# A change to a kernel

A Trainium2 kernel in Tile. Each change is traced through the code before it is run; then its result is given, and at the end why.

## The reference

~~~python
import numpy as np
import jax
import jax.numpy as jnp
def _softmax(x, axis=-1):
    return jax.nn.softmax(x, axis=axis)
def _gelu(x):
    return jax.nn.gelu(x, approximate=True)
def _silu(x):
    return jax.nn.silu(x)
def _sigmoid(x):
    return jax.nn.sigmoid(x)
def _layernorm(x, axis=-1, eps=1e-5):
    m = jnp.mean(x, axis=axis, keepdims=True)
    v = jnp.var(x, axis=axis, keepdims=True)
    return (x - m) / jnp.sqrt(v + eps)
def _scatter_add(tgt, idx, src, axis=0):
    return tgt.at[idx].add(src)
def _segment_sum(src, seg, n):
    return jax.ops.segment_sum(src, seg, n)
kernel_name = 'mk_adj_preln_d2_adj_512_f6270d'
def setup_inputs(seed: int = 0):
    np.random.seed(seed)
    _w = jnp.asarray
    def _rec_inputs():
        import jax
        import jax.numpy as jnp
        _gk = jax.random.key(seed)
        x = -0.0002928 + 1 * jax.random.normal(jax.random.fold_in(_gk, 1), (4096, 512), jnp.float32)
        _a = jax.random.bernoulli(jax.random.fold_in(_gk, 2), 0.00390625, (4096, 4096))
        _a = jnp.logical_or(_a, jnp.swapaxes(_a, -1, -2))
        _a = jnp.logical_or(_a, jnp.eye(4096, dtype=bool))
        _af = _a.astype(jnp.float32)
        _af = _af * jax.random.uniform(jax.random.fold_in(_gk, 3), (4096, 4096), jnp.float32, 0.05, 1)
        adj = _af
        return x, adj
    x, adj = _rec_inputs()
    def _L0_gnn_setup():
        import jax, jax.numpy as jnp
        import numpy as np
        N = 8192
        DIN = 512
        DOUT = 512
        key = jax.random.key(seed)
        k1, k2, k3 = jax.random.split(key, 3)
        x = jax.random.normal(k1, (N, DIN), dtype=jnp.float32)
        adj = jax.random.uniform(k2, (N, N), dtype=jnp.float32)
        W = jax.random.normal(k3, (DIN, DOUT), dtype=jnp.float32) * (1.0 / np.sqrt(DIN))
        b = jnp.zeros((DOUT,), dtype=jnp.float32)
        return {'x': x, 'adj': adj, 'W': W, 'b': b}
    _L0_gnn_all = _L0_gnn_setup()
    _L0_gnn_in = {k: v for k, v in _L0_gnn_all.items() if k in ('W', 'b', )}
    del _L0_gnn_all
    def _L1_gnn_setup():
        import jax, jax.numpy as jnp
        import numpy as np
        ALPHA = 0.2
        NEG_INF = -1000000000000.0
        key = jax.random.key(seed)
        k1, k2, k3, k4, k5 = jax.random.split(key, 5)
        N, F = (4096, 512)
        inp = jax.random.normal(k1, (N, F), dtype=jnp.float32)
        adj = jax.random.randint(k2, (N, N), 0, 2).astype(jnp.float32)
        W = jax.random.normal(k3, (F, F), dtype=jnp.float32) * (1.414 / np.sqrt(F))
        a = jax.random.normal(k4, (2 * F, 1), dtype=jnp.float32) * 0.05
        wtrans = jax.random.normal(k5, (2 * F, F), dtype=jnp.float32) * (1.414 / np.sqrt(1.5 * F))
        return {'inp': inp, 'adj': adj, 'W': W, 'a': a, 'wtrans': wtrans}
    _L1_gnn_all = _L1_gnn_setup()
    _L1_gnn_in = {k: v for k, v in _L1_gnn_all.items() if k in ('W', 'a', 'wtrans', )}
    del _L1_gnn_all
    return {
        "x": x,
        "adj": adj,
        "L0_gnn_W": _L0_gnn_in["W"],
        "L0_gnn_b": _L0_gnn_in["b"],
        "L1_gnn_W": _L1_gnn_in["W"],
        "L1_gnn_a": _L1_gnn_in["a"],
        "L1_gnn_wtrans": _L1_gnn_in["wtrans"],
    }
def reference(x, adj, L0_gnn_W, L0_gnn_b, L1_gnn_W, L1_gnn_a, L1_gnn_wtrans):
    import jax
    import jax.numpy as jnp
    def _L0_gnn_ref(x, adj, W, b):
        import jax, jax.numpy as jnp
        import numpy as np
        N = 8192
        DIN = 512
        DOUT = 512
        rowsum = adj.sum(axis=1)
        d_inv_sqrt = jnp.where(rowsum > 0, rowsum ** (-0.5), 0.0)
        normalized_adj = d_inv_sqrt[:, None] * adj * d_inv_sqrt[None, :]
        support = normalized_adj @ x
        out = support @ W + b
        return jax.nn.relu(out)
    def _L1_gnn_ref(inp, adj, W, a, wtrans):
        import jax, jax.numpy as jnp
        import numpy as np
        ALPHA = 0.2
        NEG_INF = -1000000000000.0
        F_out = W.shape[1]
        h = inp @ W
        Wh1 = h @ a[:F_out, :]
        Wh2 = h @ a[F_out:, :]
        e = jax.nn.leaky_relu(Wh1 + Wh2.T, ALPHA)
        mask = adj > 0
        attention = jax.nn.softmax(jnp.where(mask, e, NEG_INF), axis=1)
        negative_attention = -jax.nn.softmax(jnp.where(mask, -e, NEG_INF), axis=1)
        h_prime = attention @ inp
        h_prime_negative = negative_attention @ inp
        h_prime_double = jnp.concatenate([h_prime, h_prime_negative], axis=1)
        new_h_prime = h_prime_double @ wtrans
        return jax.nn.elu(new_h_prime)
    h = jnp.maximum(_layernorm(x, axis=-1), 0.0)
    x = x + _L0_gnn_ref(h, adj, L0_gnn_W, L0_gnn_b)
    h = jnp.maximum(_layernorm(x, axis=-1), 0.0)
    x = x + _L1_gnn_ref(h, adj, L1_gnn_W, L1_gnn_a, L1_gnn_wtrans)
    return x
~~~

## The kernel

This version passes the check below. Parts that the changes do not touch are left out, as marked.

~~~python
from contextlib import ExitStack
from functools import partial
import concourse.bass as bass
import concourse.tile as tile
from concourse import bass_isa, mybir
from concourse._compat import with_exitstack
F32 = mybir.dt.float32
U8 = mybir.dt.uint8
U16 = mybir.dt.uint16
I32 = mybir.dt.int32
BF16 = mybir.dt.bfloat16
AF = mybir.ActivationFunctionType
# ... lines 13 to 16 left out
P = 128
IB = 512
GROUPS = ((28, 4), (16, 4), (20, 4), (0, 4), (4, 4), (8, 4), (12, 4), (26, 2), (24, 2))
PAIR0 = 16
# ... lines 21 to 28 left out
SB = 32
NE = 8
# ... lines 31 to 48 left out
):
    nc = tc.nc
    N, F = out.shape
    NJ, NB, NT, FC = N // P, N // IB, IB // P, F // P
    NP = NJ // 2
    QJ, QR = NJ // NE, N // NE + 1
    nm = {}
    run_max = {}
    with tc.tile_pool(name="inp", bufs=1) as inp_pool, tc.tile_pool(
        name="nm_even", bufs=1
    ) as nm_even, tc.tile_pool(name="nm_odd", bufs=1) as nm_odd, tc.tile_pool(
        name="ain1", bufs=2
    ) as ain, tc.tile_pool(name="mrow", bufs=1) as mrow, tc.tile_pool(
        name="q", bufs=2
    ) as qpool, tc.tile_pool(name="wt", bufs=1) as wt_pool, tc.tile_pool(
        name="rows", bufs=1
    ) as rows, tc.tile_pool(name="tmp", bufs=1) as tmp, tc.tile_pool(
        name="p", bufs=3
    ) as p_pool, tc.tile_pool(name="u", bufs=1) as u_pool, tc.tile_pool(
        name="work1", bufs=1
    ) as work, tc.tile_pool(name="small1", bufs=2) as small:
# ... lines 70 to 74 left out
        for j in range(NJ):
            h = inp_pool.tile([P, F], F32, tag=f"inp{j}", name=f"inp{j}")
            row = j // QJ * QR + j % QJ * P
# ... lines 78 to 97 left out
        row = {}
# ... lines 99 to 169 left out
        def finish1(b, u, rl0, total1):
            rl = (rl0, inverse_sums(b, 1, total1))
            for it in range(NT):
                j = b * NT + it
                x1 = work.tile([P, F], F32, tag="x1", name=f"x1_{j}")
                nc.gpsimd.dma_start(out=x1, in_=x1_dram[j])
                pg = [bank(f"o1_{j}_{g}") for g in range(2)]
                for g in range(2):
                    for c in range(FC):
                        nc.tensor.matmul(
                            pg[g],
                            u[g][:, c, it * P : (it + 1) * P],
                            wt_sb[:, g * FC + c, :],
                            start=c == 0,
                            stop=c == FC - 1,
                        )
                y = work.tile([P, F], F32, tag="y", name=f"y1_{j}", bufs=1)
                nc.vector.tensor_scalar(y, pg[0], rl[0][:, it : it + 1], None, ALU.mult)
                nc.vector.scalar_tensor_tensor(
                    y, pg[1], rl[1][:, it : it + 1], y, ALU.mult, ALU.add
                )
                e = work.tile([P, F], F32, tag="e", name=f"e{j}")
                nc.vector.tensor_scalar(e, y, 0.0, None, ALU.min)
                nc.scalar.activation(e, e, AF.Exp)
                nc.vector.scalar_tensor_tensor(y, y, 0.0, x1, ALU.max, ALU.add)
                nc.vector.scalar_tensor_tensor(e, e, -1.0, y, ALU.add, ALU.add)
                nc.gpsimd.dma_start(out=out[j * P : (j + 1) * P, :], in_=e)
        for jp in range(NP):
# ... lines 198 to 200 left out
        for b in range(NB):
            u, total, rl0 = {}, {}, None
            for g in range(2):
                acc = [bank(f"u{b}_{g}_{c}") for c in range(FC)]
                total[g] = small.tile([P, IB], F32, tag=f"tot{g}", name=f"tot{b}_{g}", bufs=1)
                for j in range(NJ):
                    step = g * NJ + j
# ... lines 208 to 250 left out
):
    nc = tc.nc
    N, F = x.shape
    NJ = N // P
    NP = NJ // 2
    FC = F // P
    RC = N // 4
    NR = N // RB
    NH = NR // 4
    EN = N // NE
    EJ = NJ // NE
    ER = EN + 1
# ... lines 263 to 269 left out
    late0, n_late = GROUPS[-1]
    tab0, tab1 = PAIR0 // TT, PAIR1 // TT
    NK = len(CAPS)
    OUTER, INNER = ENDS[0] * P, ENDS[1] * P
    sbuf = partial(tc.tile_pool, reuse_waits="tile")
    const = ctx.enter_context(sbuf(name="const", bufs=1))
    ps = ctx.enter_context(tc.tile_pool(name="ps", bufs=8, space=PSUM))
    dram = ctx.enter_context(tc.tile_pool(name="dram", bufs=1, space=DRAM))
    def bank(name):
        return ps.tile([P, 512], F32, tag="ps", name=name)
    ones = const.tile([P, P], F32, name="ones")
    nc.vector.memset(ones, 1.0)
    ident = const.tile([P, P], F32, name="ident")
    with sbuf(name="init", bufs=1) as init:
# ... lines 284 to 286 left out
        while n < P:
            nc.vector.tensor_scalar(column[:, n : 2 * n], column[:, :n], float(n), None, ALU.add)
            n *= 2
# ... lines 290 to 309 stand in the diff
    off = [const.tile([NH, NE, NK], I32, name=f"off{g}") for g in range(2)]
    idx = [const.tile([P, NH, STR // P], I32, name=f"idx{g}") for g in range(2)]
    count = const.tile([P, 2, NK], F32, name="count")
    bounds = const.tile([P, NK], F32, name="bounds")
    for k, c in enumerate(SORTED):
        nc.gpsimd.memset(bounds[:, k : k + 1], 0.5 - c)
    listed = const.tile([P, 2, NK], F32, name="listed")
    room = [const.tile([NH, 1], F32, name=f"room{g}") for g in range(2)]
    x1_dram = [dram.tile([P, F], F32, tag=f"x1d{j}", name=f"x1d{j}") for j in range(NJ)]
    table = [
        dram.tile([NE * ER, ROW], I32, tag=f"table{g}", name=f"table{g}") for g in range(NTAB)
# ... lines 321 to 323 left out
    lst_dram = [dram.tile([NH * STR, 1], F32, tag=f"ld{g}", name=f"ld{g}") for g in range(2)]
    def rows_of(g, e):
        return table[g][e * ER : e * ER + EN, :].rearrange("(k p) c -> p k c", p=P)
    def load_adj_t(pool, b, jp):
        at = pool.tile([P, 2, IB], F32, tag="ain", name=f"at{b}_{jp}")
# ... lines 329 to 375 left out
        rows = pool.tile([P, NH * STR // P], F32, tag="deal", name=f"deal{g}", bufs=1)
# ... lines 377 to 381 left out
    def turn_lists(g, rows, pin):
        turned = bank(f"deal_ps{g}")
# ... lines 384 to 444 left out
    def half_products(r, u, p, row, chunks, end=True, pin=False, begin=True):
# ... lines 446 to 470 left out
    def invert_sums(pool, r, cs, pin=False):
        rl = pool.tile([P, 1], F32, tag="rl", name=f"rl{r}")
        i = nc.vector.reciprocal(rl, cs[:, 0:1])
        if pin:
            tc.keep_in_program_order(i)
        nc.vector.tensor_tensor(rl, rl, sign, ALU.mult)
        return rl
    def turn_u(r, u, ut, pin=False):
        tp = ps.tile([P, FC, 2, 2, SB], F32, tag="ps", name=f"tp{r}")
        for c in range(FC):
            i = nc.tensor.transpose(
                tp[:, c].rearrange("p h g i -> p (h g i)"), u[:, c * P : (c + 1) * P], ident
            )
            if pin:
                tc.keep_in_program_order(i)
        for g in range(2):
            half = ut[:, g, :, (r % 2) * RB : (r % 2 + 1) * RB]
            nc.scalar.copy(half.rearrange("p c (h i) -> p c h i", h=2), tp[:, :, :, g, :])
    late_mask = ctx.enter_context(sbuf(name="late_mask", bufs=1, side="right"))
    late_m = late_mask.tile([P, EJ, TT * P], U8, name="late_m")
    with sbuf(name="y0", bufs=1) as y_pool, sbuf(name="wa", bufs=1) as wa_pool, sbuf(name="bits", bufs=4) as bits_pool, sbuf(name="small0", bufs=4) as small, ExitStack() as rest, ExitStack() as lists:
        list_pool = lists.enter_context(sbuf(name="list", bufs=1, side="right"))
        tally = [list_pool.tile([P, EN], I32, name=f"tally{g}") for g in range(2)]
        def list_tables(pool):
            rank = pool.tile([P, EN], F32, name="rank")
            nc.gpsimd.iota(
                rank,
                [[-1, EN]],
                base=EN,
                channel_multiplier=0,
# ... lines 501 to 511 stand in the diff
                [[0, 1]],
                base=0,
                channel_multiplier=STR,
                allow_small_or_imprecise_dtypes=True,
# ... lines 516 to 521 stand in the diff
        y_tiles = {}
        for k in (2, 1, 0):
            y_tiles[k] = y_pool.tile([P, Y_PARTS[k] * F], F32, tag=f"y{k}", name=f"y{k}")
        xs, hx_t, ars, parts, y0, xrs = {}, {}, {}, {}, {}, {}
        rrs, mvs, hxs, rss = {}, {}, {}, {}
        masks, marks = {}, {}
        def block_codes(g, b):
            if b == 0:
                codes[g] = code = make_pool.tile([P, EN], F32, tag="code", name=f"code{g}")
            else:
                keys[g] = code = make_pool.tile([P, EN], F32, tag="key", name=f"code_b{g}")
            bits = make_pool.tile([P, EN], I32, tag="flag16", name=f"flag16_{g}_{b}")
            one = nc.vector.tensor_scalar
            one(bits, tally[g], 63 << 12 * b, None, ALU.bitwise_and)
            one(code, bits, 0.0, None, ALU.is_gt)
            one(bits, tally[g], 63 << 12 * b + 6, None, ALU.bitwise_and)
            one(bits, bits, 0.0, 2.0, ALU.is_gt, ALU.mult)
            nc.vector.tensor_tensor(code, code, bits, ALU.add)
        def join_codes(g):
            both = make_pool.tile([P, EN], F32, tag="flag16", name=f"both{g}")
            op, code = nc.vector.tensor_tensor, codes[g]
            op(both, code, keys[g], ALU.min)
            nc.vector.tensor_scalar(both, both, 0.0, 16.0, ALU.is_gt, ALU.mult)
            nc.vector.scalar_tensor_tensor(code, keys[g], 4.0, code, ALU.mult, ALU.add)
# ... lines 546 to 572 left out
        def make_places(g):
# ... lines 574 to 588 left out
            one(at(begin, 3), at(begin, 3), float(FIRST), None, ALU.max)
            one(at(begin, 6), at(tot, 6), -1.0, float(LEN), ALU.mult, ALU.add)
            one(at(begin, 5), at(begin, 6), float(LEN - INNER), None, ALU.min)
            op(at(begin, 5), at(begin, 5), at(tot, 5), ALU.subtract)
            op(at(begin, 4), at(begin, 5), at(tot, 4), ALU.subtract)
            one(at(free, 0), at(begin, 2), -1.0, float(OUTER), ALU.mult, ALU.add)
            one(at(free, 1), at(begin, 5), float(OUTER - LEN), None, ALU.add)
            one(at(free, 2), at(begin, 4), float(MID), None, ALU.min)
# ... lines 597 to 600 left out
            for c in range(NK):
                k = SORTED.index(CODES[c])
                one(o[:, :, c], o_ps[:, 0:NE, k], at(begin, c), float(LEN), ALU.add, ALU.min)
            one(off[g], o, start, None, ALU.add)
        def load_bias(ln_pool):
            b_row = ln_pool.tile([1, F], F32, tag="b_row", name="b_row", bufs=1)
            nc.scalar.dma_start(out=b_row, in_=b0)
            nc.gpsimd.partition_broadcast(b_bc, b_row)
        def load_weights(ln_pool):
            a_sb = small.tile([P, 2 * FC], F32, tag="a_sb", name="a_sb", bufs=1)
            nc.scalar.dma_start(out=a_sb, in_=a_cols)
            w1t = []
            for c in range(FC):
# ... lines 614 to 626 stand in the diff
                nc.gpsimd.dma_start(out=wa_bc[g], in_=wa_dram[g].partition_broadcast(P))
        def normalize(out, xt, name):
            mv = mean_var(small, xt, name, False)
# ... lines 630 to 633 left out
            nc.vector.scalar_tensor_tensor(
                r[:, 1:2], mv[:, 0:1], -1.0, r[:, 0:1], ALU.mult, ALU.mult
            )
            yield nc.scalar.activation(out, xt, AF.Relu, bias=r[:, 1:2], scale=r[:, 0:1])
        def load_x(x_pool, queue, j):
            xs[j] = x_pool.tile([P, F], F32, tag="xt", name=f"xt{j}")
            queue.dma_start(out=xs[j], in_=x[j * P : (j + 1) * P, :])
        def study_x(j):
            mv = mean_var(small, xs[j], f"a{j}", False)
            r = rrs[j] = small.tile([P, 2], F32, tag="rr", name=f"rra{j}")
# ... lines 644 to 664 stand in the diff
            for c in range(4):
                ar = ain.tile([P, RC], F32, tag="ain", name=f"ar{j}_{c}")
                nc.sync.dma_start(
# ... lines 668 to 670 left out
        def sum_part(j, c):
            if c == 0:
                parts[j] = small.tile([P, 4], F32, tag="part", name=f"part{j}")
                marks[j] = []
            ar = ars[j][c]
            nc.scalar.activation(junk, ar, AF.Identity, accum_out=parts[j][:, c : c + 1])
        def mark_part(j, c):
            m = mark_pool.tile([P, RC], BF16, tag="mark", name=f"mark{j}_{c}")
            marks[j].append(m)
            nc.vector.tensor_scalar(m, ars[j][c], 0.0, None, ALU.is_gt)
        def tally_up(j):
            g, b = j // NH, j % NH
            if b == 0:
                counts[g] = bank(f"counts{g}")
            for s in range(2):
                for c, m in enumerate(marks[j]):
                    x = s * NH + b
                    nc.tensor.matmul(
                        counts[g][c * 32 : (c + 1) * 32],
                        weight[:, 31 - x : 63 - x],
                        m[:, s * EN : (s + 1) * EN],
                        start=b == 0 and s == 0,
# ... lines 693 to 700 stand in the diff
                nc.tensor.matmul(
                    yp,
                    hx_t[j][:, c * P : (c + 1) * P],
                    w0_sb[:, c, :],
                    start=c == 0,
                    stop=c == FC - 1,
                )
            return yp
        def degree(j):
            rs = rss[j] = small.tile([P, 2], F32, tag="rs", name=f"rs{j}")
            nc.vector.tensor_reduce(rs[:, 0:1], parts.pop(j), AX.X, ALU.add)
            nc.vector.tensor_scalar(rs[:, 1:2], rs[:, 0:1], TINY, None, ALU.max)
            nc.vector.reciprocal(rs[:, 1:2], rs[:, 1:2])
        def scale(yp, j):
            rs = rss.pop(j)
            nc.scalar.activation(rs[:, 1:2], rs[:, 1:2], AF.Sqrt)
            d = d_all[:, j : j + 1]
            nc.vector.scalar_tensor_tensor(
                d, rs[:, 0:1], 0.0, rs[:, 1:2], ALU.is_gt, ALU.mult
# ... lines 720 to 724 left out
        def pack(pool, i0, j0, at, pin=False):
            nj, w = at.shape[1:]
            e, k = j0 // EJ, j0 % EJ
            late = late0 // EJ == e and i0 // TT == tab0
            if late:
                masks[i0] = late_m
            elif k == 0:
                masks[i0] = pool.tile([P, EJ, w], U8, tag="m", name=f"m{i0}_{j0}")
            m = masks[i0][:, k : k + nj]
            if pool is bits_pool:
                nc.scalar.activation(m, at, AF.Sign)
            else:
                i = nc.vector.tensor_scalar(m, at, 0.0, None, ALU.is_gt)
                if pin:
                    tc.keep_in_program_order(i)
            if k + nj == EJ:
# ... lines 741 to 747 stand in the diff
                        ],
                        in_=masks[i0][:, c:, (a - i0) * P : (b - i0) * P].bitcast(I32),
# ... lines 750 to 753 left out
        def affine(y, acc, j):
            nc.vector.scalar_tensor_tensor(y, acc, d_all[:, j : j + 1], b_bc, ALU.mult, ALU.add)
# ... lines 756 to 762 left out
        def join_blocks(i0, n, acc, work, new_w):
            ys = {}
            for x in range(n // 2):
                p16, p23, p45, p7 = acc[x]
                j0, j1 = i0 + x, i0 + n // 2 + x
                ys[j0], ys[j1] = y, v = [new_y(work, j) for j in (j0, j1)]
                w = new_w(f"w{j0}")[:, :H]
# ... lines 770 to 826 left out
        def spread_s(i0, n, pool):
            rows = bank(f"s_ps{i0}")
            tc.keep_in_program_order(
                nc.tensor.matmul(rows[:n, :P], s_all[:, i0 : i0 + n], ident, start=True, stop=True)
            )
            row = pool.tile([4, P], F32, tag="s_row", name=f"s_row{i0}", bufs=1)
            nc.scalar.copy(row[:n], rows[:n, :P])
            nc.scalar.dma_start(
                out=s_dram[i0 * P : (i0 + n) * P].rearrange("(k p) -> k p", p=P), in_=row[:n]
            )
# ... lines 837 to 873 left out
        def multiply_blocks(acc, n, jp, at, t):
            a, q = blocks_of(at, n), jp % (at.shape[1] // 2)
            ya, yb, s = y0[2 * jp], y0[2 * jp + 1], ty[jp]
            def product(x, out, left, right, first, final=False):
# ... lines 878 to 884 left out
                if jp == 0:
                    tc.keep_in_program_order(i)
            def seventh(x):
                product(x, acc[x][3], t[:, 2, q], s[:, 1], x == 0, x + 1 == n // 2)
            last = jp == NP - 1
            if last:
                for x in range(n // 2):
                    seventh(x)
            for x in range(n // 2):
# ... lines 894 to 898 left out
                product(x, p23[:, :H], a[:, q, 1, 0], yb[:, :H], True)
                product(x, p23[:, H:], t[:, 3, q], yb[:, H:], False)
# ... lines 901 to 907 stand in the diff
                nc.gpsimd.memset(dummy, float(EN))
                for g in range(2):
# ... lines 910 to 912 left out
                zero = ln_pool.tile([P, F], F32, tag="w1t", name="zero", bufs=FC)
                zero = zero[:, : ROW // 2].bitcast(I32)
                nc.gpsimd.memset(zero, 0)
                for g in range(NTAB):
                    nc.gpsimd.dma_start(
                        out=table[g].rearrange("(e r) (a c) -> e r a c", r=ER, a=2)[:, EN],
                        in_=zero[:NE].unsqueeze(1).to_broadcast([NE, 2, ROW // 2]),
                    )
                late = rows_of(tab0, late0 // EJ)[:, late0 % EJ : late0 % EJ + n_late, :]
                for k in range(n_late):
                    nc.gpsimd.dma_start(
# ... lines 924 to 929 stand in the diff
            for k in range(P // SB):
                nc.gpsimd.memset(weight[k * SB : (k + 1) * SB, 31:32], float(64**k))
            counts = {}
            w0_sb = w0_pool.tile([P, FC, F], F32, name="w0_sb")
            w0_src = w0.rearrange("(c p) f -> p c f", p=P)
            engine = mybir.EngineType
            order = {engine.PE, engine.DVE, engine.Activation, engine.SP}
            with tc.manual_schedule(engines=order):
                load_x(x_pool, nc.sync, 0)
# ... lines 939 to 946 stand in the diff
                ats = {0: load_at(at_pool, i0, n, 0, 1)}
                load_adj(ain, 1)
                ats[1] = load_at(at_pool, i0, n, 1, 1)
                yps = {}
# ... lines 951 to 965 stand in the diff
                        sum_part(q // 4, q % 4)
                        mark_part(q // 4, q % 4)
# ... lines 968 to 970 left out
                scale(yps.pop(0), 0)
                acc = [bank(f"acc{i0 + k}") for k in range(n)]
                for j in range(NJ):
                    q, turn = 4 * j + 5, j + 3 < NJ
                    if j + 5 < NJ:
                        load_x(x_pool, nc.gpsimd, j + 5)
                    if j + 2 < NJ:
                        load_adj(ain, j + 2)
                        ats[j + 2] = load_at(at_pool, i0, n, j + 2, 1)
                    tally_up(j)
                    if j and j + 2 < NJ:
# ... lines 982 to 988 stand in the diff
                    sum_parts(q + 2, q + 3)
                    multiply(acc[n // 2 :], j, ats[j], n // 2)
# ... lines 991 to 997 stand in the diff
                    sum_parts(q + 3, q + 4)
                    if j + 1 < NJ:
# ... lines 1000 to 1011 stand in the diff
        def fetch(g):
            dealt[g] = fetch_lists(g, small, nc.gpsimd)
# ... lines 1014 to 1016 left out
        def keep(g):
            keep_lists(g, dealt.pop(g))
# ... lines 1019 to 1025 left out
        def end_counts(g):
            keep_counts(g, dealt.pop(g))
            later.append((1, partial(sum_counts, g)))
        def make_lists(g):
            def rows_and_joins(c):
                count_listed(g, c, lst[g])
                li = table_rows(g, c, lst[g])
                joining.extend(partial(join, g, li, m) for m in range(c * NE, (c + 1) * NE))
# ... lines 1034 to 1072 left out
        def preparer(b, at_pool, sum_pool):
            i0, n = GROUPS[b]
            nj = 8 // n
# ... lines 1076 to 1079 left out
            def prepare(jp):
                if b == len(GROUPS) - 1:
                    return
                if 2 * jp % nj == 0:
                    at = ats.pop(jp)
                    got[jp] = at, sum_at(sum_pool, at, n, f"sums{i0}_{jp}")
                else:
                    got[jp] = got[jp - 1]
                if b == 1:
                    sum_y(jp)
# ... lines 1090 to 1092 left out
        def finisher(b, work, ys, rows, prod, copies):
            (p0, pn), n = GROUPS[b - 1], GROUPS[b][1]
            order = [p0 + k for k in ((0, 2, 1, 3) if b > 1 and pn == 4 else range(pn))]
# ... lines 1096 to 1101 left out
            def finish(jp):
# ... lines 1103 to 1105 left out
                if jp in when:
                    k = when[jp]
                    j = order[k]
                    one = finish0(work, j, ys.pop(j), rows[k % len(rows)], prod)
                    next(one)
                    if k + 2 < pn:
                        load_xr(order[k + 2])
                if tail is not None:
# ... lines 1114 to 1118 left out
                if jp > max(when) + 2:
                    if copies and (n == 4 or jp % 2):
                        copy_rows(nc.sync, copies.pop(0), p0, pn)
# ... lines 1122 to 1125 left out
        def group(b, work, at_pool, sum_pool, step, prod, rows):
            nonlocal pending, ready
            i0, n = GROUPS[b]
            nj = 8 // n
            load, prepare, _, got = ready
            ready = load_next, prepare_next, _, _ = preparer(b + 1, at_pool, sum_pool)
            ahead, lead = leads(b)
            lead_next = leads(b + 1)[1]
            copies = list(others) if n == 4 else [tab1, *later_tables[:2]]
# ... lines 1135 to 1140 stand in the diff
                        [*(bank(f"p{k}_{i0 + x}") for k in (16, 23, 45)), p7[:, x * H : (x + 1) * H]]
                        for x in range(n // 2)
                    ]
                multiply_blocks(acc, n, jp, *got[jp])
                if 2 * jp % nj == 0:
                    pack(bits_pool, i0, 2 * jp, got[jp][0])
# ... lines 1147 to 1153 left out
                if jp + lead < NP:
                    prepare(jp + lead)
                elif jp + 2 >= NP:
# ... lines 1157 to 1163 left out
                step(jp)
# ... lines 1165 to 1212 left out
        def early_pair(work, at_pool, prod, rows):
# ... lines 1214 to 1263 left out
            def product0(r):
                u0[r] = bank(f"u{r}")
                def row(k):
# ... lines 1267 to 1269 left out
            def late_product0(r):
                def row(k):
# ... lines 1272 to 1281 left out
            def step(jp):
# ... lines 1283 to 1325 left out
            def keep_late():
                for j in tiles:
                    put_row(nc.sync, tab0, j, late_h[:, j - late0])
                nc.sync.dma_start(
                    out=rows_of(tab0, late0 // EJ)[:, k : k + n_late, ROW_W:],
                    in_=late_m[:, k : k + n_late].bitcast(I32),
                )
            return late_h, ut0, late_weights, keep_late, end0, s_row
        t_pool = rest.enter_context(sbuf(name="t", bufs=1))
# ... lines 1335 to 1337 left out
        xin = rest.enter_context(sbuf(name="xin", bufs=2))
        make_pool = lists.enter_context(sbuf(name="make", bufs=1, side="right"))
        with sbuf(name="work0", bufs=2) as work, sbuf(name="rows0", bufs=1) as row_pool, sbuf(name="sums", bufs=3) as sum_pool, sbuf(name="at", bufs=6) as at_pool:
            def prod(name):
                return work.tile([P, F], F32, tag="q", name=name, bufs=1)
            with tc.manual_schedule(engines=order - {engine.PE}):
                rows = new_rows(row_pool, 3)
# ... lines 1345 to 1352 stand in the diff
                            make_lists(1)
                            make_lists(0)
# ... lines 1355 to 1361 left out
                        for todo, n in ((listing, n), (joining, m)):
                            for _ in range(n):
                                if todo:
                                    todo.pop(0)()
                        wait_steps()
                    group(b, work, at_pool, sum_pool, step, prod, rows)
                while listing:
                    listing.pop(0)()
                while joining:
                    joining.pop(0)()
                lists.close()
                late_h, ut0, late_weights, keep_late, end0, s_row = early_pair(work, at_pool, prod, rows)
    def sparse_layer1():
        nonlocal verdict
        with ExitStack() as pools:
            def pool(name, bufs):
                return pools.enter_context(sbuf(name=name, bufs=bufs))
# ... lines 1379 to 1384 left out
            wts = []
            def part_of_wt(g):
                wts.append(pool(f"wt{g}", 1).tile([P, FC, F], F32, name=f"wt{g}"))
# ... lines 1388 to 1394 left out
            deal = pool("deal", 1)
# ... lines 1396 to 1403 left out
            gath, wgt, us, uts, srow = {}, {}, {}, {PAIR0: ut0}, {PAIR0 // 4: s_row}
# ... lines 1405 to 1417 left out
            def weights(r):
# ... lines 1419 to 1432 left out
                for k in range(n_late if r in with_late else 0):
                    q = lates[r][:, k].rearrange("p h g i -> p (h g i)")
                    nc.vector.tensor_tensor(total, total, q, ALU.add)
                wgt[r] = (p, total)
            def weigh_late(r):
                lates[r] = late_pool.tile([P, n_late, 2, 2, SB], F32, tag="pl", name=f"pl{r}")
                s = srow[r // 8][:, r % 8 * RB : (r % 8 + 1) * RB]
                late_weights(r, lates[r], s, small, False)
            def product(r):
                p, total = wgt.pop(r)
                rl = None if r in first else inverse_sums(small, r, total)
                u = bank(f"u{r}")
                def row(k):
                    gt, k0, n = parts(r)[k >= parts(r)[1][1]]
                    return gt[:, k - k0, :F].bitcast(F32)
                half_products(r, u, p, row, HALVES[r % 2], r not in with_late)
                if r in with_late:
                    ks = range(n_late)
                    half_products(r, u, lates.pop(r), lambda k: late_h[:, k, :F], (ks, ks), begin=False)
                rl = rl or inverse_sums(small, r, total)
                us[r] = work.tile([P, F], F32, tag="us", name=f"us{r}")
                nc.scalar.activation(us[r], u, AF.Copy, scale=rl)
            def turn(r):
# ... lines 1456 to 1475 stand in the diff
                y = work.tile([P, F], F32, tag="y", name=f"y1_{j}", bufs=1)
                nc.vector.scalar_tensor_tensor(y, po, 0.0, x1, ALU.max, ALU.add)
                nc.vector.scalar_tensor_tensor(e, e, -1.0, y, ALU.add, ALU.add)
                nc.sync.dma_start(out=out[j * P : (j + 1) * P, :], in_=e)
            pairs = [(PAIR0 + n) % (NR // 2) for n in range(1, NR // 2)]
# ... lines 1481 to 1487 stand in the diff
            wanted.remove(PAIR0 // 4)
            load_s(wanted.pop(0))
# ... lines 1490 to 1495 left out
            weights(order[0])
            turns = [end0(n, small, work) for n in range(2)]
            keep_late()
            weights(order[1])
            def load_wt(g):
                nc.sync.dma_start(
                    out=wts[g],
# ... lines 1503 to 1505 left out
            for k, r in enumerate(order):
# ... lines 1507 to 1511 left out
                if k % 6 == 1 and k // 6 < len(later_tables):
                    for j, n in GROUPS[-3 if k > 12 else -2 :]:
                        tc.keep_in_program_order(copy_rows(nc.sync, later_tables[k // 6], j, n))
                if k + 4 - k % 2 < len(order):
                    for a in ((0,), (1, 2))[k % 2]:
                        gather1(order[k + 4 - k % 2] // 2, a)
                if k + 2 < len(order):
                    weights(order[k + 2])
                    if wanted and order[k + 2] % 8 == 7:
                        load_s(wanted.pop(0))
# ... lines 1522 to 1528 stand in the diff
                    dealt = fetch_lists(0, deal, nc.sync)
                if k == 11:
                    keep_lists(0, turn_lists(0, dealt, False))
# ... lines 1532 to 1539 stand in the diff
        verdict[0:1, 0:1],
        min_val=0,
        max_val=P,
        skip_runtime_bounds_check_because="a sum of 128 zeros and ones",
    )
    with tc.If(bad > 0):
        dense_layer1(
            tc, adj_t, wtrans, out, x1_dram, table[tab0], s_all, t_all, ident, ones, load_adj_t, bank
        )
def kernel(x, adj, L0_gnn_W, L0_gnn_b, L1_gnn_W, L1_gnn_a, L1_gnn_wtrans):
# ... lines 1550 to 1569 left out
    args.append(nc.dram_tensor("out", (n, f), F32, kind="ExternalOutput").ap())
# ... lines 1571 to 1574 left out
~~~

## The check

Each version is built for the chip and then run in the instruction-level simulator with its race detector on. The run must end, and the outputs must be finite and agree with the reference within bounds. A version can fail by a data race, a semaphore race, a deadlock, NaN or inf, wrong values, a read of memory that it has not written, or a refusal by the build. The simulator fills memory that was never written with NaN and refuses most reads of bytes that still belong to an earlier tile. Tile gives a tile its slot at its first write; tiles of one tag take their slots in the order in which the code first writes them, while other ready work may be reordered; a deadlock over slots is found when the kernel is built.

## Change 1, to the kernel above

~~~diff
--- before.py
+++ after.py
@@ -290,20 +290,19 @@
         line = bank("line")
         nc.tensor.matmul(line[:, :P], column[0:1, :], ones[0:1, :], start=True, stop=True)
         nc.vector.tensor_tensor(ident, column, line[:, :P], ALU.is_equal)
-    ident16 = const.tile([P, P], BF16, name="ident16")
-    nc.gpsimd.tensor_copy(ident16, ident)
     d_all = const.tile([P, NJ], F32, name="d_all")
     s_all = const.tile([P, NJ], F32, name="s_all")
     t_all = const.tile([P, NJ], F32, name="t_all")
     base = const.tile([P, 1], F32, name="base")
     nc.vector.tensor_copy(base, line[:, 0:1])
     eighth = const.tile([P, 1], F32, name="eighth")
-    nc.vector.memset(eighth, 0.0)
-    for e in range(1, NE):
-        step = const.tile([P, 1], F32, tag="step", name=f"step{e}")
-        nc.vector.tensor_scalar(step, base, e * NH - 0.5, None, ALU.is_gt)
-        nc.vector.tensor_tensor(eighth, eighth, step, ALU.add)
-    nc.vector.tensor_scalar(base, eighth, float(ER), float(EN), ALU.mult, ALU.add)
+    def make_base():
+        nc.vector.memset(eighth, 0.0)
+        for e in range(1, NE):
+            step = const.tile([P, 1], F32, tag="step", name=f"step{e}")
+            nc.vector.tensor_scalar(step, base, e * NH - 0.5, None, ALU.is_gt)
+            nc.vector.tensor_tensor(eighth, eighth, step, ALU.add)
+        nc.vector.tensor_scalar(base, eighth, float(ER), float(EN), ALU.mult, ALU.add)
     sign = const.tile([P, 1], F32, name="sign")
     for k in range(P // SB):
         nc.gpsimd.memset(sign[k * SB : (k + 1) * SB, :], (1.0, -1.0)[k % 2])
@@ -501,11 +500,6 @@
                 allow_small_or_imprecise_dtypes=True,
             )
             before = pool.tile([P, NE + 1, NH], F32, name="before")
-            nc.gpsimd.memset(before[:, 0, :], 0.0)
-            for e in range(NE):
-                nc.vector.tensor_tensor(
-                    before[:, e + 1, :], before[:, e, :], ident[:, e * NH : (e + 1) * NH], ALU.add
-                )
             start = pool.tile([NH, 1], F32, name="start")
             nc.gpsimd.iota(
                 start,
@@ -516,6 +510,12 @@
             )
             return rank, before, start
         rank, before, start = list_tables(list_pool)
+        def fill_before():
+            nc.vector.memset(before[:, 0, :], 0.0)
+            for e in range(NE):
+                nc.vector.tensor_tensor(
+                    before[:, e + 1, :], before[:, e, :], ident[:, e * NH : (e + 1) * NH], ALU.add
+                )
         codes, keys, lst = {}, {}, {}
         b_bc = wa_pool.tile([P, F], F32, name="b_bc")
         wa_bc = [wa_pool.tile([P, F], F32, tag=f"wa{g}", name=f"wa{g}") for g in range(2)]
@@ -614,13 +614,13 @@
                 w1t.append(ln_pool.tile([P, F], F32, tag="w1t", name=f"w1t{c}", bufs=FC))
                 nc.scalar.dma_start(out=w1t[c], in_=w1_t[c * P : (c + 1) * P, :])
             return a_sb, w1t
-        def weight_rows(ln_pool, a_sb, w1t):
+        def weight_rows(a_sb, w1t):
             wp = bank("wa_ps")
             for c in range(FC):
                 nc.tensor.matmul(
                     wp[0:2, :], a_sb[:, c::FC], w1t[c], start=c == 0, stop=c == FC - 1
                 )
-            row = ln_pool.tile([2, F], F32, tag="wa_row", name="wa_row", bufs=1)
+            row = turned_pool.tile([2, F], F32, tag="wa_row", name="wa_row", bufs=1)
             nc.scalar.copy(row, wp[0:2, :])
             nc.scalar.dma_start(out=wa_dram, in_=row)
             for g in range(2):
@@ -644,21 +644,21 @@
             nc.vector.tensor_scalar(r[:, 0:1], mv[:, 1:2], EPS, None, ALU.add)
             nc.vector.reciprocal(r[:, 0:1], r[:, 0:1])
             mvs[j] = mv
-        def norm_x(ln_pool, j):
+        def norm_x(j):
             r, mv = rrs.pop(j), mvs.pop(j)
             nc.scalar.activation(r[:, 0:1], r[:, 0:1], AF.Sqrt)
             nc.vector.scalar_tensor_tensor(
                 r[:, 1:2], mv[:, 0:1], -1.0, r[:, 0:1], ALU.mult, ALU.mult
             )
-            hxs[j] = ln_pool.tile([P, F], F32, tag="hx", name=f"hx{j}", bufs=2)
+            hxs[j] = hx_pool.tile([P, F], F32, tag="hx", name=f"hx{j}")
             nc.scalar.activation(hxs[j], xs.pop(j), AF.Relu, bias=r[:, 1:2], scale=r[:, 0:1])
         def turn_x(j):
             tp, hx = bank(f"tx{j}"), hxs.pop(j)
             for c in range(FC):
                 nc.tensor.transpose(tp[:, c * P : (c + 1) * P], hx[:, c * P : (c + 1) * P], ident)
             return tp
-        def keep_x(ln_pool, j, tp):
-            hx_t[j] = ln_pool.tile([P, F], F32, tag="hx_t", name=f"hx_t{j}", bufs=4)
+        def keep_x(j, tp):
+            hx_t[j] = turned_pool.tile([P, F], F32, tag="hx_t", name=f"hx_t{j}", bufs=4)
             nc.vector.tensor_copy(hx_t[j], tp)
         def load_adj(ain, j):
             ars[j] = []
@@ -693,8 +693,10 @@
                         stop=b == NH - 1 and s == 1,
                     )
             del marks[j]
-            if b == NH - 1:
-                nc.vector.tensor_copy(tally[g], counts.pop(g))
+            if b == NH - 1 and g == 0:
+                keep_tally(g)
+        def keep_tally(g):
+            nc.vector.tensor_copy(tally[g], counts.pop(g))
         def project(w0_sb, j):
             yp = bank(f"yp{j}")
             for c in range(FC):
@@ -741,7 +743,8 @@
                 for t in range(i0 // TT, (i0 + w // P - 1) // TT + 1):
                     a, b = max(i0, t * TT), min(i0 + w // P, (t + 1) * TT)
                     c = late0 % EJ + n_late if late else 0
-                    queue = nc.scalar if pool is bits_pool else nc.gpsimd
+                    last = j0 + nj == NJ
+                    queue = nc.scalar if pool is bits_pool or last else nc.gpsimd
                     (nc.sync if i0 == late0 else queue).dma_start(
                         out=rows_of(t, e)[
                             :, c:, ROW_W + (a - t * TT) * P // 4 : ROW_W + (b - t * TT) * P // 4
@@ -901,7 +904,7 @@
                 if not last:
                     seventh(x)
         i0, n = GROUPS[0]
-        with sbuf(name="w0", bufs=1) as w0_pool, sbuf(name="ain", bufs=9) as ain, sbuf(name="xs", bufs=5) as x_pool, sbuf(name="at6", bufs=5) as at_pool, sbuf(name="bits6", bufs=3) as bits6, sbuf(name="ln", bufs=3) as ln_pool, sbuf(name="marks", bufs=6) as mark_pool:
+        with sbuf(name="w0", bufs=1) as w0_pool, sbuf(name="ain", bufs=9) as ain, sbuf(name="xs", bufs=5) as x_pool, sbuf(name="at6", bufs=5) as at_pool, sbuf(name="turned", bufs=1) as turned_pool, sbuf(name="bits6", bufs=3) as bits6, sbuf(name="hx", bufs=2) as hx_pool, sbuf(name="marks", bufs=6) as mark_pool, sbuf(name="ln", bufs=3) as ln_pool:
             def clear():
                 dummy = ln_pool.tile([P, F], F32, tag="w1t", name="dummy", bufs=FC)
                 dummy = dummy[:, : NH * STR // P]
@@ -924,6 +927,7 @@
                         out=late[:, k].rearrange("p (a c) -> p a c", a=2),
                         in_=zero.unsqueeze(1).to_broadcast([P, 2, ROW // 2]),
                     )
+            turned_pool.tile([P, 24], F32, name="fill")
             junk = mark_pool.tile([P, RC], BF16, name="junk", bufs=1)
             weight = mark_pool.tile([P, 63], BF16, name="weight", bufs=1)
             nc.gpsimd.memset(weight, 0.0)
@@ -939,8 +943,7 @@
                 load_x(x_pool, nc.scalar, 1)
                 for c in range(FC):
                     (nc.sync, nc.scalar)[c // 2].dma_start(out=w0_sb[:, c, :], in_=w0_src[:, c, :])
-                for j in range(2, 5):
-                    load_x(x_pool, nc.scalar, j)
+                load_x(x_pool, nc.scalar, 2)
                 warm = small.tile([P, 1], F32, tag="warm", name="warm0", bufs=1)
                 nc.scalar.activation(warm, ones[:, 0:1], AF.Sqrt)
                 load_adj(ain, 0)
@@ -951,15 +954,17 @@
                 for j in range(2):
                     study_x(j)
                 for j in range(2):
-                    norm_x(ln_pool, j)
-                    keep_x(ln_pool, j, turn_x(j))
+                    norm_x(j)
+                    load_x(x_pool, nc.scalar, j + 3)
+                for j in range(2):
+                    keep_x(j, turn_x(j))
                 for j in range(3):
                     if j == 0:
                         study_x(2)
-                        norm_x(ln_pool, 2)
+                        norm_x(2)
                     yps[j] = project(w0_sb, j)
                     if j == 0:
-                        keep_x(ln_pool, 2, turn_x(2))
+                        keep_x(2, turn_x(2))
                 study_x(3)
                 def sum_parts(n0, n1):
                     for q in range(n0, min(n1, 4 * NJ)):
@@ -982,7 +987,7 @@
                         yps[j + 2] = project(w0_sb, j + 2)
                     sum_parts(q, q + 1)
                     if turn:
-                        norm_x(ln_pool, j + 3)
+                        norm_x(j + 3)
                     sum_parts(q + 1, q + 2)
                     multiply(acc[: n // 2], j, ats[j])
                     tp = turn_x(j + 3) if turn else None
@@ -991,7 +996,7 @@
                     if j + 4 < NJ:
                         study_x(j + 4)
                     if turn:
-                        keep_x(ln_pool, j + 3, tp)
+                        keep_x(j + 3, tp)
                     pack(bits6, i0, j, ats.pop(j))
                     if j + 1 < NJ:
                         degree(j + 1)
@@ -1000,12 +1005,16 @@
                         scale(yps.pop(j + 1), j + 1)
                     if j == 1:
                         clear()
+                    if j == 4:
+                        make_base()
+                    if j == 5:
+                        fill_before()
                     if j == 3:
                         load_bias(ln_pool)
                     if j == NJ - 8:
                         vectors = load_weights(ln_pool)
-                    if j == NJ - 2:
-                        weight_rows(ln_pool, *vectors)
+                    if j == NJ - 5:
+                        weight_rows(*vectors)
         pending = (GROUPS[0], partial(evict, i0, acc))
         listing, joining, later = [], [], []
         verdict = ready = None
@@ -1135,6 +1144,8 @@
             for jp in range(NP):
                 if jp == 0:
                     ys = pending[1](work, prod)
+                    if b == 1:
+                        prepare(1)
                     finish = finisher(b, work, ys, rows, prod, copies)
                     p7 = bank(f"p7_{i0}")
                     acc = [
@@ -1345,8 +1356,8 @@
                 ready = preparer(1, at_pool, sum_pool)
                 for jp in range(leads(1)[0]):
                     ready[0](jp)
-                for jp in range(2):
-                    ready[1](jp)
+                ready[1](0)
+                keep_tally(1)
                 for b in range(1, len(GROUPS) - 1):
                     def step(jp):
                         if jp == 0 and b == 1:
@@ -1456,20 +1467,25 @@
                 if r % 2 == 0:
                     uts[r // 2] = ut_pool.tile([P, 2, FC, P], F32, tag="ut", name=f"ut{r // 2}")
                 turn_u(r, us.pop(r), uts[r // 2])
+            def project1(j, g):
+                if g == 0:
+                    halves[j] = bank(f"o1_{j}")
+                for c in range(FC):
+                    i = nc.tensor.matmul(
+                        halves[j],
+                        uts[j][:, g, c, :],
+                        wts[g][:, c, :],
+                        start=g == 0 and c == 0,
+                        stop=g == 1 and c == FC - 1,
+                    )
+                    if c == 0:
+                        tc.keep_in_program_order(i)
             def finish1(j):
-                ut = uts.pop(j)
                 x1 = work.tile([P, F], F32, tag="x1", name=f"x1_{j}")
                 nc.sync.dma_start(out=x1, in_=x1_dram[j])
-                po = bank(f"o1_{j}")
-                for g in range(2):
-                    for c in range(FC):
-                        nc.tensor.matmul(
-                            po,
-                            ut[:, g, c, :],
-                            wts[g][:, c, :],
-                            start=g == 0 and c == 0,
-                            stop=g == 1 and c == FC - 1,
-                        )
+                project1(j, 1)
+                del uts[j]
+                po = halves.pop(j)
                 e = work.tile([P, F], F32, tag="eo", name=f"eo{j}", bufs=1)
                 nc.vector.tensor_scalar(e, po, 0.0, None, ALU.min)
                 nc.scalar.activation(e, e, AF.Exp)
@@ -1481,7 +1497,7 @@
             pairs.remove(PAIR1)
             pairs.insert(1, PAIR1)
             with_late = (2 * pairs[0], 2 * pairs[0] + 1)
-            lates = {}
+            lates, halves = {}, {}
             order = [r for n in pairs for r in (2 * n, 2 * n + 1)]
             first = order[:4]
             wanted = list(dict.fromkeys(r // 8 for r in order))
@@ -1522,7 +1538,7 @@
                 if k:
                     turn(order[k - 1])
                 if k == 1:
-                    spread_s(late0, n_late, deal)
+                    project1(PAIR0, 0)
                 if k == 2:
                     finish1(PAIR0)
                 if k == 8:
@@ -1532,8 +1548,12 @@
                 if k == 40:
                     verdict = judge(small)
                 if k % 2 and k > 1:
-                    finish1(order[k - 3] // 2)
+                    project1(order[k - 3] // 2, 0)
+                elif k > 2:
+                    finish1(order[k - 4] // 2)
+            finish1(order[-3] // 2)
             turn(order[-1])
+            project1(order[-1] // 2, 0)
             finish1(order[-1] // 2)
     sparse_layer1()
     bad = nc.values_load(
~~~

### Trace

1. The hunks, in the diff's order:
   - Constants: `ident16` goes. The `eighth`/`base` arithmetic moves into `make_base()`.
   - `before` is filled later, in `fill_before()`, on the vector engine.
   - `weight_rows`, `norm_x` and `keep_x` take tiles from `turned_pool` and `hx_pool` instead of `ln_pool`.
   - `tally_up` copies only `counts[0]`; `keep_tally(1)` is called later.
   - `pack` sends the last chunk on `nc.scalar`.
   - The pools are reordered and a [P, 24] tile `fill` is added.
   - The prologue loads x3 and x4 after `norm_x(0)` and `norm_x(1)`; both norms precede both turns.
   - The main loop adds `make_base` at j=4 and `fill_before` at j=5; `weight_rows` moves from NJ-2 to NJ-5.
   - `prepare(1)` of group 1 moves behind `pending[1]`.
   - `finish1` of layer 1 is split into `project1(j, 0)` and `project1(j, 1)` over a bank kept in `halves`.
   - At k=1, `spread_s(late0, n_late, deal)` is replaced by `project1(PAIR0, 0)`.

2. Is `base` or `before` read too early? `base` first takes `line[:, 0:1]`, and `make_base` finishes it at j=4. `before` is filled at j=5, when `ident` is long complete. The printed list work (`block_codes`, `table_rows`, `make_lists`) runs in the group phase after the j loop. `nc.vector.memset(before[:, 0, :], 0.0)` is a legal SBUF write. The seven `step` tiles share one slot and are written and read in turn on one engine. This closes for the printed readers. Whether an omitted line still names `ident16` cannot be seen; none printed does.

3. Prologue slots. `hx` has two buffers: `norm_x(0)` and `norm_x(1)` fill both, `turn_x(0)` and `turn_x(1)` pop and read both, then `norm_x(2)` takes the first again. `xs` has five slots for x0 to x4, written in the order 0, 1, 2, 3, 4. `hx_t` keeps four: 0, 1, 2, then j+3. `project(0)` runs in the prologue (`range(3)`), so hx_t0 is spent before hx_t4 needs its slot at j=1. No cycle.

4. Tally. NR is 4096/64 = 64 and NH is 16 (RB = 64 agrees with P/RB = 2 halves per pair). At j=15 `keep_tally(0)` runs inline. At j=31 `counts[1]` stays in its bank. Could it block a bank? The accumulators hold 4, counts hold 1, and 3 remain for rotation. The next holder of many banks is group 1's `p7` and `acc`, in code after `keep_tally(1)`; that copy reads only finished matmuls and its destination `tally[1]` exists. Both list consumers come later. `block_codes(1, ...)` therefore reads a written `tally[1]`.

5. `prepare(1)`. Group 1 has n=4, nj=2, so `2*1 % 2 == 0` and it pops `ats[1]`. It runs at jp=0 inside `group`. But `group` rebinds `ready` first: is `prepare` still group 1's? `load, prepare, _, got = ready` comes before the rebinding, so it is. `got[1]` is first used at jp=1. This closes.

6. `weight_rows` at j=27 follows `load_weights` at j=24, so `vectors` exists. Its `row` is a [2, F] tile; the three DMAs are plain and Tile orders them by tile dependency. `pack`'s queue change for the last chunk alters only the issuing engine, and the wait on the mask remains.

7. Layer 1 product split. `pairs` holds 31 entries, so `order` has 62 and k runs 0 to 61.
   - k=1: `project1(16, 0)` opens `halves[16]` over `uts[16] = ut0`; k=2 runs `finish1(16)`.
   - k=3: `project1(order[0] // 2, 0)`; `turn(order[1])` was at k=2, so ut is complete. k=4: `finish1(order[0] // 2)`.
   - k=31: project on order[28]; k=32: finish on order[28]. Same pair.
   - k=61: project on order[58]; after the loop `finish1(order[-3] // 2)` is order[59], the same pair. Then `turn(order[61])`, project and finish the last pair.
   
   Each pair opens once with `start` at g=0, c=0 and stops at g=1, c=3. The open group has its own bank, so no other `first_mm` clears its bits (the Trainium skill's PSUM page states that clearing covers the bank and quadrants written). Pair 17 is finished at k=4 and pair order[4]//2's ut is allocated at k=5: two live at most, as before. Where `load_wt(0)` is called is left out; Tile orders it if it is traced earlier.

8. The removed call. `spread_s(late0, n_late, deal)` with (24, 2) transposes `s_all[:, 24:26]` into a row and writes `s_dram[3072:3328]`. Who writes those bytes now? No hunk adds another `spread_s`. The printed text holds no other call for `late0`; the passing code placed it after `early_pair`, since group (24, 2) is the last and ends there.

9. Who reads them? `wanted = list(dict.fromkeys(r // 8 for r in order))` minus 4 includes 6, since pairs 24 to 27 give r = 48 to 55. Eight r of 64 rows are 512 rows, so block 6 is rows 3072 to 3583, tiles 24 to 27. `weigh_late` confirms the layout: `srow[r // 8][:, r % 8 * RB : ...]`. `load_s(wanted.pop(0))` runs at start and whenever `order[k + 2] % 8 == 7`, so block 6 is loaded in the loop, after the old k=1 position. Tiles 26 and 27 belong to group (26, 2); tiles 24 and 25 were given by the removed call.

10. Could another source supply them? `srow` is seeded only with `{PAIR0 // 4: s_row}`, block 4. `dense_layer1` takes `s_all` directly, which does not help the sparse path. The body of `load_s` and parts of `early_pair` are left out, but they are unchanged, and the earlier version needed nothing more than the one call with `late0`. Unless that call was a duplicate, `s_dram[3072:3328]` is never written, and the loaded row for r = 48 to 51 holds the simulator's fill. That fill is NaN, so the attention weights and outputs of those rows would be NaN too if the read itself is let through.

11. Weighing. The pool moves, the tally delay and the product split close by steps 3 to 7. The lost `spread_s` does not depend on the schedule: block 6 is loaded on every run. The forecast is a read of never-written `s_dram` bytes, met first at `load_s(6)`; the alternative name for the same event is NaN.

Verdict before the run: it reads memory that it has not written, or goes out of bounds (chance of passing: 10 in 100).

### Result

The version produced NaN or inf.

~~~text
NonfiniteError: sd_149 has 32768 nan elements, 50%
~~~

## Trying a fix

Steps 8 to 10 found it. `sd_149` is likely `s_dram`, as block 6's load reads it: 65536 elements fit [128, 512], and 32768 NaN are 256 columns, exactly `s_dram[3072:3328]`. The repair must restore `spread_s(late0, n_late, deal)` at its old place, before that load.

~~~diff
--- before.py
+++ after.py
@@ -1539,4 +1539,5 @@
                     turn(order[k - 1])
                 if k == 1:
+                    spread_s(late0, n_late, deal)
                     project1(PAIR0, 0)
                 if k == 2:
~~~

The call fills the missing 256 values where the passing version did, and the split product stays. Its bank is released after the copy to `row`, so the open bank of `halves[PAIR0]` should still fit among eight, and the `deal` pool regains only a row it held before. Remaining risk: the NaN stopped the run, so a later fault of the split or the pinned order on the tensor engine could still be hidden. Chance of passing: 85 in 100.

The patched version passed the check.

The run confirms that restoring the one call is enough for the simulator's check; the patched version was not run on a chip. It cures the fault and keeps the early `project1(PAIR0, 0)`, giving up only the removal of `spread_s`. That `sd_149` is `s_dram`, as block 6's load reads it, remains likely, as the try says. The pool moves, the delayed tally and the split product passed together and were not tested singly.

## Why change 1 failed

The deciding rule is the check's: each part of a DRAM buffer of the kernel's own (not an input) that is read needs an earlier writer. Tile orders accesses but cannot supply a missing one. Before the change the call at `k == 1`, ahead of block 6's load, wrote `s_dram[3072:3328]`. A chip would be harmed too: it would weigh r = 48 to 51 with whatever those DRAM bytes held (not run).

The trace in hindsight. Steps 8 and 9 decided it: the removed call, its range and the reader in block 6. The verdict named a read of unwritten memory; the check reported NaN, the other outcome that steps 10 and 11 had allowed. The result settles step 10's doubt whether the call was a duplicate, since the patched version differs by that call alone and passes. The pass also agrees, in the simulator, with the closures of steps 2 to 7. Step 7's "Pair 17 is finished at k=4" and step 9's placing of block 6's load rested on `PAIR1`, which is left out; steps 9 and 10 also rested on the unseen body of `load_s`.

To carry over. When a change removes or replaces a call that writes memory, compute the range that the call wrote, and find another writer for each part of it that is still read, ahead of the reader. A removed producer of a DRAM range leaves no dependency for Tile to enforce.
